# A change to a kernel

A Trainium2 kernel in raw Bass. Each change is traced through the code before it is run; then its result is given, and at the end why.

## The inputs

From the reference program:

~~~python
kernel_name = 'mk_adaln_d1_jaxref_r8_5e7944'
~~~

The reference program's inputs, by name, type and shape:

~~~text
L0_attn_x: float32 [16, 512, 128]
L0_attn_w_qkv: float32 [3072, 128]
L0_attn_w_out: float32 [128, 1024]
L0_ffn_Wqkv: float32 [384, 128]
L0_ffn_bqkv: float32 [384]
L0_ffn_Wo: float32 [128, 128]
L0_ffn_bo: float32 [128]
L0_ffn_g1: float32 [128]
L0_ffn_be1: float32 [128]
L0_ffn_g2: float32 [128]
L0_ffn_be2: float32 [128]
L0_ffn_Wg: float32 [8, 128]
L0_ffn_W1: float32 [8, 128, 512]
L0_ffn_b1: float32 [8, 512]
L0_ffn_W2: float32 [8, 512, 128]
L0_ffn_b2: float32 [8, 128]
L0_c: float32 [16, 128]
L0_wmod: float32 [128, 768]
~~~

## The kernel

This version passes the check below. Parts that the changes do not touch are left out, as marked.

~~~python
from contextlib import ExitStack
import concourse.bass as bass
from concourse import mybir
F32 = mybir.dt.float32
F32R = mybir.dt.float32r
BF = mybir.dt.bfloat16
I32 = mybir.dt.int32
U32 = mybir.dt.uint32
ALU = mybir.AluOpType
ACT = mybir.ActivationFunctionType
AX = mybir.AxisListType
P = 128
NB, T, C = 16, 512, 128
NH, G = 16, 8
NI = NB * G
NT = NB * T // P
NE, DF = 8, 512
NS = NT + NE
RW = 3 * C + 1
IX, XC, GC = C, C + 1, 2 * C + 1
STR = NB * T + P
OOB = 1 << 20
EPS = 1e-5
WK, NW = 96, T // 64
def program(nc, a, out, debug=None):
    x_d = a["x"].rearrange("(n p) c -> p n c", p=P)
    x1_d = nc.dram_tensor("x1_scratch", [T, NB, C], F32).ap()
    md_d = nc.dram_tensor("mod_scratch", [2, NB, 3 * C], F32).ap()
    xs_d = nc.dram_tensor("sorted_scratch", [NE * STR + NE * P, RW], F32).ap()
    top = ExitStack()
    with top:
        def sbt(ctx, name, shape, dt=F32):
            return ctx.enter_context(nc.sbuf_tensor(name, shape, dt))
        def sem(name):
            return top.enter_context(nc.semaphore(name))
        banks = [top.enter_context(nc.psum_tensor(f"bank{i}", [P, 512], F32)) for i in range(8)]
        ident = sbt(top, "ident", [P, P])
        identb = sbt(top, "identb", [P, P], BF)
        b1t = sbt(top, "b1t", [P, NE * 4])
        modp = sbt(top, "modp", [P, 3 * C])
        bc = sbt(top, "bc", [P, 6, C])
        wfa = sbt(top, "wfa", [P, 4 * C + NE + 3])
        con = sbt(top, "con", [P, 8 * NE + NS])
        rows = sbt(top, "rows", [P, NT], I32)
        trf = sbt(top, "trf", [P, 2 * P])
        bkf = sbt(top, "bkf", [P, P])
        s_l2 = sem("s_l2")
        s_pre = sem("a_pre")
        p1 = ExitStack()
        mod = sbt(p1, "mod", [P, NB, 3 * C])
        cos = sbt(p1, "cos", [P, T])
        sin = sbt(p1, "sin", [P, T])
# ... lines 53 to 57 left out
        zrow = sbt(p1, "zrow", [P, RW])
        xt = [sbt(p1, f"xt{n}", [P, 4, C]) for n in range(4)]
        hh = sbt(p1, "hh", [P, 4, C])
        xn = sbt(p1, "xn", [P, 4, C])
# ... lines 62 to 91 left out
        otl = [sbt(p1, f"otl{n}", [P, T], F32R) for n in range(2)]
        yt = sbt(p1, "yt", [P, T])
        x1 = [sbt(p1, f"x1{n}", [P, 4, C]) for n in range(2)]
        s_x = [sem(f"a_x{n}") for n in range(4)]
        s_ct = sem("a_ct")
# ... lines 97 to 125 left out
        s_xl = sem("a_xl")
        s_pj = sem("a_pj")
        s_rope = sem("a_rope")
        s_sw = [sem("a_sw0"), sem("a_sw1")]
        s_add = sem("a_add")
        s_sc = sem("a_sc")
        s_mx = sem("a_mx")
        s_exp = sem("a_exp")
        s_ri = sem("a_ri")
        s_nm = sem("a_nm")
        s_tr = sem("a_tr")
        s_te = sem("a_te")
        s_ve = sem("a_ve")
        s_vd = [sem(f"a_vd{n}") for n in range(4)]
        s_pv = sem("a_pv")
        s_ot = sem("a_ot")
        s_op = sem("a_op")
        s_y = sem("a_y")
        s_woh = sem("a_woh")
        s_wol = sem("a_wol")
        s_ol = sem("a_ol")
        s_yt = sem("a_yt")
        s_x1 = sem("a_xo")
        s_x1d = [sem("a_x1d0"), sem("a_x1d1")]
        PJ, SC, TR, OB, ACC = banks[0:2], banks[2:4], banks[4:6], banks[6], banks[7]
        LS, LE, LT, LV, LO, LY = 2, 3, 4, 5, 6, 9
        SLOTS = NI + LY
        plan = [("xn", 0)]
        for s in range(SLOTS):
            if s < NI:
                plan += [("rope", s, 0), ("rope", s, 1)]
            if s >= LY and (s - LY) % G == G - 1:
                plan.append(("yt", (s - LY) // G))
            if s < NI:
                if s % G == 6 and s // G + 1 < NB:
                    plan.append(("xn", s // G + 1))
                plan.append(("v", s))
        pj_use = {w: n for n, w in enumerate(plan)}
        def vd_count(n):
            return (32 if n % 4 == 3 else 48) * (n // 4 + 1)
        with nc.Block() as blk:
            @blk.sync
            def _(sp):
                def x_in(b):
                    sp.dma_start(xt[b % 4][:, :, :], x_d[:, 4 * b:4 * b + 4, :]).then_inc(s_x[b % 4], 16)
                x_in(0)
                sp.dma_start(ct[:, :], a["ct"]).then_inc(s_ct, 16)
                for n in range(2):
                    c = slice(384 * n, 384 * n + 384)
                    sp.dma_start(wmod[:, c], a["wmod"][:, c]).then_inc(s_wm[n], 16)
                    if n == 0:
                        sp.dma_start(ident[:, :], a["ident"]).then_inc(s_id, 16)
                for n in range(3):
                    c = slice(1024 * n, 1024 * n + 1024)
                    sp.dma_start(wf3[:, c], a["wqkv"][:, c]).then_inc(s_wf[n], 16)
                sp.dma_start(cos[:, :], a["cos"]).then_inc(s_cs, 16)
                sp.dma_start(sin[:, :], a["sin"]).then_inc(s_cs, 16)
                sp.dma_start(mf[:, :], a["masks"]).then_inc(s_mf, 16)
                for n in range(2):
                    sp.dma_start(x1[n][:, :, :], a["wo"][:, 4 * n:4 * n + 4, :]).then_inc(s_wo, 16)
                sp.dma_start(b1t[:, :], a["b1"]).then_inc(s_b1, 16)
                for b in range(1, 4):
                    x_in(b)
# ... lines 189 to 192 left out
                for b in range(2):
                    sp.dma_start(mod[:, b, :], md_d[0, b:b + 1, :].to_broadcast([P, 3 * C])).then_inc(s_md, 16)
                for s in range(SLOTS):
                    if s < NI:
                        sp.wait_ge(s_rope, 2 * s + 2)
                        if s >= 2:
                            sp.wait_ge(s_add, s - 1)
                        for k in range(4):
                            d, m = slice(32 * k, 32 * k + 32), slice(32 * (k ^ 1), 32 * (k ^ 1) + 32)
                            sp.dma_start(sw[s % 2][d, :, :], mm[s % 2][m, 1, :, :]).then_inc(s_sw[s % 2], 16)
                        half, j = divmod(s, 4)
                        v = vw[half % 2]
                        if half >= 2:
                            sp.wait_ge(s_pv, 4 * (half - 2) + 4)
                        else:
                            sp.wait_ge(s_zi, 1)
                            sp.wait_ge(s_wlo, 3)
                            sp.wait_ge(s_mk, 3)
                        sp.wait_ge(s_ve, s + 1)
                        sp.dma_start(v[32:96, 2 * j, :], vn[j][0:64, :]).then_inc(s_vd[j], 16)
                        sp.dma_start(v[0:96, 2 * j + 1, :], vn[j][32:128, :]).then_inc(s_vd[j], 16)
                        if j < 3:
                            sp.dma_start(v[0:32, 2 * j + 2, :], vn[j][96:128, :]).then_inc(s_vd[j], 16)
                    if s == NI - 8:
                        for dst, src in ((bc[:, :, :].rearrange("p a b -> p (a b)"), "bc"), (wfa, "fw"), (con, "con"),
                                         (rows, "rows"), (trf, "tri")):
                            sp.dma_start(dst[:, :], a[src]).then_inc(s_l2, 16)
                        sp.dma_start(bkf[:, :], a["blk"][:, 0:P]).then_inc(s_l2, 16)
                    if s == 0:
                        sp.wait_ge(s_gt, 14)
                        sp.dma_start(md_d[1], ms[:, 1, :]).then_inc(s_mp, 16)
                    if s % G == 3 and s // G + 2 < NB:
                        b = s // G + 2
                        sp.dma_start(mod[:, b, :], md_d[0, b:b + 1, :].to_broadcast([P, 3 * C])).then_inc(s_md, 16)
                    if s == NI - 7:
                        sp.wait_ge(s_mp, 32)
                        for r in range(P // NB):
                            sp.dma_start(modp[r * NB:(r + 1) * NB, :], md_d[1]).then_inc(s_mp, 16)
                    if s < NE:
                        sp.dma_start(xs_d[NE * STR + s * P:NE * STR + (s + 1) * P, :], zrow[:, :]).then_inc(s_pre, 16)
                    if s >= LY and (s - LY) % G == G - 1:
                        b = (s - LY) // G
                        sp.wait_ge(s_x1, b + 1)
                        sp.dma_start(x1_d.rearrange("(j p) b c -> b p j c", p=P)[b], x1[b % 2][:, :, :])\
                          .then_inc(s_x1d[b % 2], 16)
                        if b + 4 < NB:
                            x_in(b + 4)
                sp.wait_ge(s_x1d[0], 16 * (NB // 2))
                sp.wait_ge(s_x1d[1], 16 * (NB // 2))
                sp.wait_ge(s_pre, 16 * NE)
                sp.wait_ge(s_b1, 16)
                sp.wait_ge(s_mp, 32 + 16 * (P // NB))
            @blk.tensor
            def _(pe):
                def bank_of(w):
                    n = pj_use[w]
                    if n >= 2:
                        v = plan[n - 2]
                        if v[0] == "rope":
                            pe.wait_ge(s_rope, 2 * v[1] + v[2] + 1)
                        elif v[0] == "v":
                            pe.wait_ge(s_ve, v[1] + 1)
                        elif v[0] == "yt":
                            pe.wait_ge(s_y, v[1] + 1)
                        else:
                            pe.wait_ge(s_xl, v[1] + 1)
                    return PJ[n % 2]
                def to_columns(b):
                    dst = bank_of(("xn", b))
                    pe.wait_ge(s_xn, b + 1)
                    if b == 0:
                        pe.wait_ge(s_xr, 1)
                    for j in range(4):
                        ins = pe.transpose(dst[:, j * P:(j + 1) * P], xn[:, j, :], ident[:, :])
                    ins.then_inc(s_pj, 1)
                def values(n):
                    b, h, j = n // 8, n // 4 % 2, n % 4
                    o = 2048 + 512 * h
                    dst = bank_of(("v", n))
                    x0, x1_ = (t[b % 2][:, j * P:(j + 1) * P] for t in (xh, xl))
                    if n % 8 == 0:
                        pe.wait_ge(s_wlo, 3)
                        pe.wait_ge(s_xl, b + 1)
                    pe.matmul(dst[:, :], x0, wh[:, o:o + 512], start=True, stop=False)
                    pe.matmul(dst[:, :], x0, wl[:, o:o + 512], start=False, stop=False)
                    pe.matmul(dst[:, :], x1_, wh[:, o:o + 512], start=False, stop=True).then_inc(s_pj, 1)
                pe.wait_ge(s_si, 3)
                for n in range(2):
# ... lines 281 to 284 left out
                pe.wait_ge(s_gt, 2)
                pe.matmul(banks[4][:, 0:2 * C], ident[0:NB, 0:1].to_broadcast([NB, P]), ms[:, 0, 0:2 * C], start=True, stop=True)\
                    .then_inc(s_mb, 1)
                to_columns(0)
                for s in range(SLOTS):
                    if s < NI:
                        b, g = divmod(s, G)
                        if g == 0:
                            pe.wait_ge(s_xl, b + 1)
                        for j in range(2):
                            dst = bank_of(("rope", s, j))
                            o = j * NH * 64 + g * P
                            if s == 0:
                                pe.wait_ge(s_wlo, j + 1)
                            pe.matmul(dst[:, :], wh[:, o:o + P], xh[b % 2][:, :], start=True, stop=False)
                            pe.matmul(dst[:, :], wh[:, o:o + P], xl[b % 2][:, :], start=False, stop=False)
                            pe.matmul(dst[:, :], wl[:, o:o + P], xh[b % 2][:, :], start=False, stop=True).then_inc(s_pj, 1)
                    i = s - LO
                    if 0 <= i < NI:
                        b, g = divmod(i, G)
                        pe.wait_ge(s_ot, i + 1)
                        if i == 0:
                            pe.wait_ge(s_woh, 2)
                            pe.wait_ge(s_wol, 2)
                        if g == 0 and b:
                            pe.wait_ge(s_yt, b)
                        pe.matmul(ACC[:, :], woh[:, g, :], oth[i % 2][:, :], start=(g == 0), stop=False, skip_group_check=True)
                        pe.matmul(ACC[:, :], wol[:, g, :], oth[i % 2][:, :], start=False, stop=False, skip_group_check=True)
                        pe.wait_ge(s_ol, i + 1)
                        pe.matmul(ACC[:, :], woh[:, g, :], otl[i % 2][:, :], start=False, stop=(g == G - 1),
                                  skip_group_check=True).then_inc(s_op, 1)
                    i = s - LS
                    if 0 <= i < NI:
                        if i:
                            pe.wait_ge(s_mx, 2 * i)
                        pe.wait_ge(s_add, i + 1)
                        t = qk[i % 2]
                        for p in range(4):
                            for e in range(2):
                                w = 2 * p + e
                                for h in range(2):
                                    r = slice(64 * h, 64 * h + 64)
                                    ins = pe.matmul(SC[h][64 * e:64 * e + 64, p * WK:(p + 1) * WK],
                                                    t[r, 0, 32 + 64 * w:96 + 64 * w], t[r, 1, 64 * w:64 * w + WK],
                                                    start=True, stop=True, skip_group_check=True)
                        ins.then_inc(s_sc, 1)
                    i = s - LY
                    if 0 <= i < NI and i % G == G - 1:
                        b = i // G
                        dst = bank_of(("yt", b))
                        pe.wait_ge(s_yt, b + 1)
                        for j in range(4):
                            ins = pe.transpose(dst[:, j * P:(j + 1) * P], yt[:, j * P:(j + 1) * P], ident[:, :])
                        ins.then_inc(s_pj, 1)
                    if s < NI and s % G == 6 and s // G + 1 < NB:
                        to_columns(s // G + 1)
                    i = s - LV
                    if 0 <= i < NI:
                        half = i // 4
                        if i % 4 == 0:
                            for j in range(4):
                                pe.wait_ge(s_vd[j], vd_count(4 * half + j))
                        if i:
                            pe.wait_ge(s_ot, i)
                            pe.wait_ge(s_ol, i)
                        pe.wait_ge(s_te, 2 * i + 2)
                        for w in range(NW):
                            for h in range(2):
                                c = 128 * (i % 4) + 64 * h
                                ins = pe.matmul(OB[64 * h:64 * h + 64, 64 * w:64 * w + 64],
                                                vw[half % 2][:, w, c:c + 64], pT[i % 2][:, h, 64 * w:64 * w + 64],
                                                start=True, stop=True, skip_group_check=True)
                        ins.then_inc(s_pv, 1)
                    if s < NI:
                        values(s)
                    i = s - LT
                    if 0 <= i < NI:
                        pe.wait_ge(s_nm, i + 1)
                        if i == 0:
                            pe.wait_ge(s_hm, 2)
                        for h in range(2):
                            if i:
                                pe.wait_ge(s_te, 2 * i - 1 + h)
                            for p in range(4):
                                ins = pe.transpose(TR[h][0:WK, p * P:(p + 1) * P], pr[i % 2][:, h, p, :], ident[:, :])
                            ins.then_inc(s_tr, 1)
            @blk.vector
            def _(dve):
                n = [0]
                def link(ins):
                    n[0] += 1
                    ins.then_inc(s_dv, 1)
                    dve.wait_ge(s_dv, n[0])
                def layer_stats(b):
                    x = xt[b % 4]
                    dve.wait_ge(s_x[b % 4], 16 * (b // 4 + 1))
                    for j in range(4):
                        dve.bn_stats(st[:, j, :], x[:, j, :]).then_inc(s_st, 1)
                    dve.wait_ge(s_st, 8 * b + 4)
                    if b:
                        dve.wait_ge(s_hc, b)
                    for j in range(4):
                        dve.bn_aggr(mv[:, j, :], st[:, j, :]).then_inc(s_st, 1)
                def centre(b):
                    dve.wait_ge(s_ln, 2 * b + 2)
                    if b:
                        dve.wait_ge(s_xn, b)
                    for j in range(4):
                        ins = dve.tensor_scalar(hh[:, j, :], xt[b % 4][:, j, :], mv[:, j, 0:1], lnr[:, j:j + 1],
                                                ALU.subtract, ALU.mult)
                    ins.then_inc(s_hc, 1)
                def x_low(b):
                    dve.wait_ge(s_xh, b + 1)
                    dve.tensor_tensor(xl[b % 2][:, :], PJ[pj_use[("xn", b)] % 2][:, :], xh[b % 2][:, :].bitcast(F32),
                                      ALU.subtract).then_inc(s_xl, 1)
                layer_stats(0)
# ... lines 401 to 422 left out
                def w_low(k):
                    c = slice(1024 * k, 1024 * k + 1024)
                    dve.wait_ge(s_whi, k + 1)
                    if k == 0:
                        dve.scalar_tensor_tensor(out=wl[:, c], in0=wf3[:, c], scalar=-0.125, in1=wh[:, c].bitcast(F32),
                                                 op0=ALU.mult, op1=ALU.subtract).then_inc(s_wlo, 1)
                    else:
                        dve.tensor_tensor(wl[:, c], wf3[:, c], wh[:, c].bitcast(F32), ALU.subtract).then_inc(s_wlo, 1)
                centre(0)
                gates(0)
                dve.wait_ge(s_mb, 1)
                dve.wait_ge(s_hc, 1)
                dve.tensor_tensor(hh[:, :, :], hh[:, :, :], banks[4][:, C:2 * C].unsqueeze(1).to_broadcast([P, 4, C]), ALU.mult)\
                    .then_inc(s_hm, 1)
                dve.wait_ge(s_hm, 1)
                dve.tensor_tensor(hh[:, :, :], hh[:, :, :], banks[4][:, 0:C].unsqueeze(1).to_broadcast([P, 4, C]), ALU.add)\
                    .then_inc(s_hm, 1)
                dve.wait_ge(s_hm, 2)
# ... lines 441 to 454 left out
                dve.tensor_scalar(msk[0:64, 1, :], mf[0:64, 320:320 + WK], -1.0, None, ALU.mult).then_inc(s_mk, 1)
                dve.tensor_scalar(msk[64:128, :, :], mf[64:128, 384:384 + WK].unsqueeze(1).to_broadcast([64, 2, WK]),
                                  -1.0, None, ALU.mult).then_inc(s_mk, 1)
                dve.tensor_copy(identb[:, :], ident[:, :]).then_inc(s_mk, 1)
                layer_stats(1)
                for s in range(SLOTS):
                    for j in range(2):
                        if s < NI:
                            u = pj_use[("rope", s, j)]
                            dve.wait_ge(s_pj, u + 1)
                            if s == 0:
                                dve.wait_ge(s_cs, 32)
                            if s >= 2 and j == 0:
                                dve.wait_ge(s_add, s - 1)
                                dve.wait_ge(s_sw[s % 2], 64 * (s // 2))
                            dve.tensor_tensor(mm[s % 2][:, 0, j, :], PJ[u % 2][:, :], cos[:, :], ALU.mult)
                            dve.tensor_tensor(mm[s % 2][:, 1, j, :], PJ[u % 2][:, :], sin[:, :], ALU.mult)\
                                .then_inc(s_rope, 1)
                    i = s - LS
                    if 0 <= i < NI:
                        dve.wait_ge(s_sc, i + 1)
                        if i == 0:
                            dve.wait_ge(s_mk, 3)
                        if i >= 2:
                            dve.wait_ge(s_exp, 2 * i - 2)
                        for h in range(2):
                            for p in range(4):
                                ins = dve.tensor_tensor_reduce(ms_[i % 2][:, h, p, :], SC[h][:, p * WK:(p + 1) * WK],
                                                               msk[:, min(p, 1), :], 1.0, 3.0e38, ALU.add, ALU.min,
                                                               mn[i % 2][:, h, p:p + 1])
                            ins.then_inc(s_mx, 1)
                    if s % G == 6 and s // G + 1 < NB:
                        x_low(s // G + 1)
                    i = s - LO
                    if 0 <= i < NI and i % G == G - 1:
                        b = i // G
                        dve.wait_ge(s_op, i + 1)
                        if b:
                            dve.wait_ge(s_pj, pj_use[("yt", b - 1)] + 1)
                        dve.tensor_copy(yt[:, :], ACC[:, :]).then_inc(s_yt, 1)
                    i = s - LY
                    if 0 <= i < NI and i % G == G - 1:
                        b = i // G
                        u = pj_use[("yt", b)]
                        dve.wait_ge(s_pj, u + 1)
                        if b >= 2:
                            dve.wait_ge(s_x1d[b % 2], 16 * (b // 2))
                        dve.tensor_tensor(x1[b % 2][:, :, :], PJ[u % 2][:, :].rearrange("p (j c) -> p j c", j=4),
                                          mod[:, b:b + 1, 2 * C:].to_broadcast([P, 4, C]), ALU.mult).then_inc(s_y, 1)
                    i = s - LE
                    if 0 <= i < NI:
                        dve.wait_ge(s_exp, 2 * i + 2)
                        if i >= 2:
                            dve.wait_ge(s_nm, i - 1)
                        dve.reciprocal(ri[i % 2][:, :], sums[i % 2][:, :]).then_inc(s_ri, 1)
                    i = s - LV
                    if 0 <= i < NI:
                        dve.wait_ge(s_ot, i + 1)
                        if i >= 2:
                            dve.wait_ge(s_op, i - 1)
                        dve.tensor_tensor(otl[i % 2][:, :], OB[:, :], oth[i % 2][:, :].bitcast(F32), ALU.subtract)\
                            .then_inc(s_ol, 1)
                    if s in (2, 3):
                        m = s - 2
                        dve.wait_ge(s_woh, m + 1)
                        dve.tensor_tensor(wol[:, 4 * m:4 * m + 4, :], x1[m][:, :, :],
                                          woh[:, 4 * m:4 * m + 4, :].bitcast(F32), ALU.subtract).then_inc(s_wol, 1)
                    b, r = s // G + 1, s % G
                    if b < NB:
                        if r == 1:
                            centre(b)
                    if r == 7 and b + 1 < NB:
                        layer_stats(b + 1)
            @blk.gpsimd
            def _(pool):
# ... lines 530 to 532 left out
                def shape(b):
                    md = mod[:, b:b + 1, :]
                    pool.wait_ge(s_st, 8 * b + 8)
                    if b:
# ... lines 537 to 542 left out
                    pool.wait_ge(s_hc, b + 1)
                    pool.tensor_tensor(hh[:, :, :], hh[:, :, :], md[:, :, C:2 * C].to_broadcast([P, 4, C]), ALU.mult)\
                        .then_inc(s_hm, 1)
                    yield
                    pool.wait_ge(s_hm, 2 * b + 1)
                    pool.tensor_tensor(hh[:, :, :], hh[:, :, :], md[:, :, 0:C].to_broadcast([P, 4, C]), ALU.add)\
                        .then_inc(s_hm, 1)
                    yield
                def scale(b):
                    pool.wait_ge(s_sq, 4 * b + 4)
                    if b:
                        pool.wait_ge(s_xn, b)
                    pool.tensor_scalar(rms[:, :], ssq[:, :], 1.0 / C, 1e-6, ALU.mult, ALU.add).then_inc(s_rm, 1)
                    pool.wait_ge(s_rm, 2 * b + 1)
                    pool.tensor_tensor(rms[:, :], rms[:, :], nhalf[:, :], ALU.pow).then_inc(s_rm, 1)
# ... lines 558 to 569 left out
                sh = iter(())
                for s in range(SLOTS):
                    i = s - 1
                    if 0 <= i < NI:
                        pool.wait_ge(s_sw[i % 2], 64 * (i // 2 + 1))
                        if i >= 2:
                            pool.wait_ge(s_sc, i - 1)
                        pool.tensor_tensor(qk[i % 2][:, :, 32:], mm[i % 2][:, 0, :, :], sw[i % 2][:, :, :], ALU.add)\
                            .then_inc(s_add, 1)
                    i = s - LE
                    if 0 <= i < NI:
                        pool.wait_ge(s_ri, i + 1)
                        t = pr[i % 2][:, :, :, :].rearrange("p h w k -> p (h w) k")
                        pool.tensor_tensor(t, t, ri[i % 2][:, :].unsqueeze(2).to_broadcast([P, 8, WK]), ALU.mult)\
                            .then_inc(s_nm, 1)
                    b, r = s // G + 1, s % G
                    if b < NB:
                        if r == 0:
                            sh = shape(b)
                        if r < 3:
                            next(sh)
                        if r == 4:
                            scale(b)
                    i = s - LY
                    if 0 <= i < NI and i % G == G - 1:
                        b = i // G
                        pool.wait_ge(s_y, b + 1)
                        pool.tensor_tensor(x1[b % 2][:, :, :], x1[b % 2][:, :, :], xt[b % 4][:, :, :], ALU.add)\
                            .then_inc(s_x1, 1)
            @blk.scalar
            def _(act):
                def squares(b):
                    act.wait_ge(s_hm, 2 * b + 2)
                    if b:
                        act.wait_ge(s_rm, 2 * b - 1)
                    for j in range(4):
                        if b or j:
                            act.wait_ge(s_sq, 4 * b + j)
                        act.activation(sq[:, :], hh[:, j, :], ACT.Square, accum_out=ssq[:, j:j + 1]).then_inc(s_sq, 1)
                def scaled(b):
                    act.wait_ge(s_rm, 2 * b + 2)
                    if b:
                        act.wait_ge(s_pj, pj_use[("xn", b - 1)] + 1)
                    for j in range(4 if b else 2):
                        ins = act.activation(xn[:, j, :], hh[:, j, :], ACT.Copy, scale=rms[:, j:j + 1])
                    ins.then_inc(s_xn, 1)
                def x_high(b):
                    u = pj_use[("xn", b)]
                    act.wait_ge(s_pj, u + 1)
                    if b >= 2:
                        act.wait_ge(s_pj, pj_use[("rope", 8 * (b - 2) + 7, 1)] + 1)
                    act.activation(xh[b % 2][:, :], PJ[u % 2][:, :], ACT.Copy).then_inc(s_xh, 1)
                act.wait_ge(s_ct, 16)
                act.activation(ctw[:, 0, :], ct[:, :], ACT.Exp, scale=-1.0).then_inc(s_e, 1)
                for n in range(3):
                    c = slice(1024 * n, 1024 * n + 1024)
                    act.wait_ge(s_wf[n], 16)
                    act.activation(wh[:, c], wf3[:, c], ACT.Copy, scale=(-0.125, 1.0, 1.0)[n]).then_inc(s_whi, 1)
                scaled(0)
                x_high(0)
                for s in range(SLOTS):
                    i = s - LV
                    if 0 <= i < NI:
                        if i >= 2:
                            act.wait_ge(s_pv, i - 1)
# ... lines 635 to 637 left out
                    i = s - LE
                    if 0 <= i < NI:
                        for h in range(2):
                            act.wait_ge(s_mx, 2 * i + h + 1)
                            if i >= 2 and h == 0:
                                act.wait_ge(s_tr, 2 * (i - 2) + 2)
                                act.wait_ge(s_ri, i - 1)
# ... lines 645 to 648 left out
                            ins.then_inc(s_exp, 1)
                    if s % G == 6 and s // G + 1 < NB:
                        x_high(s // G + 1)
                    i = s - LV
                    if 0 <= i < NI:
                        act.wait_ge(s_pv, i + 1)
                        if i >= 2:
                            act.wait_ge(s_op, i - 1)
                        act.activation(oth[i % 2][:, :], OB[:, :], ACT.Copy).then_inc(s_ot, 1)
                    if s in (1, 2):
                        m = s - 1
                        act.wait_ge(s_wo, 32)
                        act.activation(woh[:, 4 * m:4 * m + 4, :], x1[m][:, :, :], ACT.Copy).then_inc(s_woh, 1)
                    b, r = s // G + 1, s % G
                    if s < NI:
                        u = pj_use[("v", s)]
                        act.wait_ge(s_pj, u + 1)
                        if s >= 4:
                            act.wait_ge(s_vd[s % 4], vd_count(s - 4))
                        else:
                            act.wait_ge(s_wlo, 3)
                        act.activation(vn[s % 4][:, :], PJ[u % 2][:, :], ACT.Copy).then_inc(s_ve, 1)
                    if b < NB:
                        if r == 3:
                            squares(b)
                        if r == 5:
                            scaled(b)
        p1.close()
        if debug == 1:
            return
        phase2(nc, a, out, top, sbt, sem, banks, x1_d, xs_d,
               (ident, identb, b1t, modp, bc, wfa, con, rows, trf, bkf, s_l2), debug)
def phase2(nc, a, out, top, sbt, sem, banks, x1_d, xs_d, keep, debug):
    ident, identb, b1t, modp, bc, wfa, con, rows, trf, bkf, s_l2 = keep
    NQ = NT // 4
    NR = 11
    rr = sbt(top, "rr", [P, 4 * NR, RW])
    w8 = con[:, 0:4 * NE].rearrange("p (j e) -> p j e", e=NE)
    ebase = con[:, 4 * NE:8 * NE].rearrange("p (j e) -> p j e", e=NE)
    steps = con[:, 8 * NE:]
    carry = sbt(top, "carry", [P, NE])
    slot = sbt(top, "slot", [P, NT], I32)
    w2 = sbt(top, "w2", [P, NE, 4, C])
    gcol = sbt(top, "gcol", [P, 3])
    s_sca = [sem(f"s_sca{n}") for n in range(4)]
    p2 = ExitStack()
    wf, wfo, wg, fb = wfa[:, 0:3 * C], wfa[:, 3 * C:4 * C], wfa[:, 4 * C:4 * C + NE], wfa[:, 4 * C + NE:]
    gg = sbt(p2, "gg", [P, 2, C])
    blk_m = sbt(p2, "blkm", [P, 4, 32], BF)
    trb = sbt(p2, "trb", [P, 2 * P], BF)
    nhalf = sbt(p2, "fnh", [P, 8])
    hc = [sbt(p2, f"hc{n}", [P, 4, C]) for n in range(2)]
    h2 = [sbt(p2, f"h2{n}", [P, 4, C]) for n in range(7)]
    hT = [sbt(p2, f"hT{n}", [P, 4 * P]) for n in range(2)]
    qT = [sbt(p2, f"fq{n}", [P, 4 * P]) for n in range(2)]
    kT = [sbt(p2, f"fk{n}", [P, 4 * P]) for n in range(2)]
    va = [sbt(p2, f"fv{n}", [P, 4, C]) for n in range(3)]
    mx = sbt(p2, "fmx", [P, 16])
# ... lines 707 to 764 left out
    X, RING = banks[0:4], banks[4:8]
    FIRST, LAST = -3, NQ + 6
    order = []
    for s in range(FIRST, LAST):
        order += [w for w in (("t1", s), ("q", s), ("k", s), ("rk", s - 6), ("pt", s - 2), ("v", s), ("t3", s - 5),
                              ("lg", s - 5), ("wo", s - 3)) if 0 <= w[1] < NQ]
    r_use = {w: n for n, w in enumerate(order)}
    emptied = {"t1": s_he, "q": s_qe, "k": s_ke, "pt": s_pe, "v": s_ve, "t3": s_ye, "lg": s_le, "wo": s_u, "rk": s_rkd}
    def ring(*w):
        return RING[r_use[w] % 4]
    def quad(v):
        return 0 <= v < NQ
    def norms(s):
        return 4 * len([v for v in range(FIRST, s + 1) if quad(v + 2) or quad(v - 4)])
# ... lines 779 to 789 left out
    NG = 8
# ... lines 791 to 801 left out
    NX, NF = NR, 4
# ... lines 803 to 823 left out
    s_hx = sem("s_hx")
    s_m2 = sem("s_m2")
    s_b2b = sem("s_b2b")
    s_ux = sem("s_ux")
    s_zx = sem("s_zx")
    s_fin = [sem(f"s_fin{n}") for n in range(NF)]
    TY, HB, MB = banks[0:2], banks[2:4], banks[4:8]
    NQX = NS // 4
    def expert_words(eng):
        return nc.values_load_multi_w_load_instructions(pki[0:1, :], [eng], min_val=0, max_val=NE ** NG - 1)[1]
    def expert(words, t):
        return (words[t // NG] >> (3 * (t % NG))) & (NE - 1)
    def quad_rows(u):
        k = 4 * (u % NR)
        return rr[:, k:k + 4, :]
    with nc.Block() as blk:
        @blk.sync
        def _(sp):
            for u in range(NQ):
                if u >= 3:
                    sp.wait_ge(s_b1, 8 * (u - 2))
                if u >= NR:
                    sp.wait_ge(s_sca[(u - NR) % 4], 64 * ((u - NR) // 4 + 1))
                    sp.wait_ge(s_cn, u - NR + 1)
                src = x1_d[32 * u:32 * u + 32].rearrange("(k t) b c -> (t b) k c", k=4)
                sp.dma_start(quad_rows(u)[:, :, XC:XC + C], src).then_inc(s_xq[u % 3], 16)
                if 3 <= u < NR + 3:
                    sp.wait_ge(s_po, 5)
                    sp.dma_start(quad_rows(u - 3)[:, :, GC:GC + C], gg[:, 0:1, :].to_broadcast([P, 4, C])).then_inc(s_fl[(u - 3) % 2], 16)
                if u == 3:
                    for e in range(2):
                        sp.dma_start(w1s[e][:, :], a["W1"][:, e * DF:(e + 1) * DF]).then_inc(s_ws[e], 16)
                if u == 6:
                    sp.dma_start(w2[:, :, :, :], a["W2"]).then_inc(s_l3, 16)
                    sp.dma_start(b2r[:, :], a["b2"]).then_inc(s_l3, 16)
            sp.wait_ge(s_pz, 2)
            sp.wait_ge(s_pad, 1)
            for e in range(NE // 2):
                row = sp.value_load(padi[0:1, e:e + 1], min_val=0, max_val=NE * STR - P)
                sp.dma_start(xs_d[bass.ds(row, P), :], pad[:, :]).then_inc(s_pd, 16)
            sp.wait_ge(s_pd, 16 * NE)
            for n in range(4):
                sp.wait_ge(s_sca[n], 16 * NT // 4)
            sp.wait_ge(s_te, 1)
            for q in range(NQX):
                if q >= NX:
                    sp.wait_ge(s_fin[(q - NX) % NF], 64 * ((q - NX) // NF + 1))
                for k in range(4):
                    row = sp.value_load(offi[0:1, 4 * q + k:4 * q + k + 1], min_val=0, max_val=NE * (STR + P) - P)
                    sp.dma_start(xs[q % NX][:, k, :], xs_d[bass.ds(row, P), :]).then_inc(s_xs[q % NX], 16)
        @blk.gpsimd
        def _(pool):
# ... lines 876 to 883 left out
            pool.memset(pad[:, IX:IX + 1].bitcast(I32), OOB).then_inc(s_pz, 1)
            pool.wait_ge(s_l2, 16 * 6)
            for n in range(2):
                pool.tensor_tensor(gg[:, n, :], modp[:, 2 * C:], bc[:, 2 + n, :], ALU.mult).then_inc(s_po, 1)
            pool.wait_ge(s_po, 5)
            n = 0
            for s in range(FIRST, LAST):
# ... lines 891 to 908 left out
                if quad(u):
                    x = quad_rows(u)[:, :, XC:XC + C]
                    pool.wait_ge(s_cn, u + 1)
                    pool.tensor_tensor(x, x, gg[:, 1:2, :].to_broadcast([P, 4, C]), ALU.add).then_inc(s_c0, 1)
                u = s - 1
                if quad(u):
                    pool.wait_ge(s_ri, u + 1)
                    t = pp[u % 2][:, :, :].rearrange("p h (j k) -> p (h j) k", j=4)
                    pool.tensor_tensor(t, t, ri[u % 2][:, :].unsqueeze(2).to_broadcast([P, 16, 32]), ALU.mult)\
                        .then_inc(s_nm, 1)
                u = s - 6
# ... lines 920 to 931 left out
            def scatter(w, k):
                pool.indirect_dma_start(out=out[:, :], out_offset=bass.IndirectOffsetOnAxis(
                    ap=xs[w % NX][:, k, IX:IX + 1].bitcast(U32), axis=0), in_=ox[w % 3][:, k, :], in_offset=None,
                    bounds_check=NB * T - 1, oob_is_err=False).then_inc(s_fin[w % NF], 16)
# ... lines 936 to 954 left out
        def _(pe):
            def bank(*w):
                n = r_use[w]
                if n >= 4:
                    kind, v = order[n - 4]
                    pe.wait_ge(emptied[kind], v + 1)
                return RING[n % 4]
            pe.wait_ge(s_l2, 16 * 6)
            pe.transpose(X[0][:, 0:P], bc[:, 0, :], ident[:, :])
            pe.transpose(X[0][:, P:2 * P], bc[:, 1, :], ident[:, :])
            pe.transpose(X[0][:, 2 * P:3 * P], bc[:, 4, :], ident[:, :]).then_inc(s_eo, 1)
            pe.wait_ge(s_do, 7)
            pe.wait_ge(s_ao, 1)
            for s in range(FIRST, LAST):
                u = s
                if quad(u):
                    pe.wait_ge(s_h2, 2 * u + 2)
                    dst = bank("t1", u)
                    for j in range(4):
                        ins = pe.transpose(dst[:, j * P:(j + 1) * P], h2[u % 7][:, j, :], ident[:, :])
                    ins.then_inc(s_r, 1)
                u = s - 1
# ... lines 977 to 1063 left out
            def turn(r):
                q, k = divmod(r, 2)
                pe.wait_ge(s_xs[q % NX], 64 * (q // NX + 1))
                if r >= 2:
                    pe.wait_ge(s_yl, r - 1)
                for h in range(2):
                    ins = pe.transpose(TY[r % 2][:, h * P:(h + 1) * P], xs[q % NX][:, 2 * k + h, 0:C], ident[:, :])
                ins.then_inc(s_ty, 1)
            def up(t, e):
                r, h = divmod(t, 2)
                pe.wait_ge(s_yl, r + 1)
                if t >= 2:
                    pe.wait_ge(s_hx, t - 1)
                y0, y1 = (y[r % 2][:, h * P:(h + 1) * P] for y in (yh, yl))
                for c in range(4):
                    o = HB[t % 2][:, c * P:(c + 1) * P]
                    pe.matmul(o, w1h[:, bass.ds(e * DF + c * P, P)], y0, start=True, stop=False)
                    pe.matmul(o, w1h[:, bass.ds(e * DF + c * P, P)], y1, start=False, stop=False)
                    ins = pe.matmul(o, w1l[:, bass.ds(e * DF + c * P, P)], y0, start=False, stop=True)
                ins.then_inc(s_hm, 1)
            def down(t, e):
                q, k = divmod(t, 4)
                pe.wait_ge(s_hx, t + 1)
                if t >= 4:
                    pe.wait_ge(s_b2b, t - 3)
                for c in range(4):
                    ins = pe.matmul(MB[k][:, 0:C], hx[t % 3][:, c, :],
                                    w2f[:, bass.ds(e * DF + c * C, C)], start=(c == 0), stop=(c == 3))
                ins.then_inc(s_m2, 1)
# ... lines 1093 to 1199 left out
            def high(r):
                act.wait_ge(s_ty, r + 1)
                if r >= 2:
                    act.wait_ge(s_hm, 2 * (r - 1))
                act.activation(yh[r % 2][:, :], TY[r % 2][:, 0:2 * P], ACT.Copy).then_inc(s_yh, 1)
# ... lines 1205 to 1219 left out
        def _(dve):
            def stats(src, k, u, m, done):
                if u:
                    dve.wait_ge(done, 8 * u)
                for j in range(4):
                    dve.bn_stats(st[k][:, j, :], src[:, j, :]).then_inc(done, 1)
                dve.wait_ge(done, 8 * u + 4)
                for j in range(4):
                    dve.bn_aggr(m[:, k, j, :], st[k][:, j, :]).then_inc(done, 1)
            def prepare():
                dve.wait_ge(s_l2, 16 * 6)
                dve.tensor_tensor(modp[:, 0:C], modp[:, 0:C], bc[:, 4, :], ALU.add).then_inc(s_do, 1)
                for g in range(4):
                    r = slice(32 * g, 32 * g + 32)
                    dve.tensor_copy(blk_m[r, :, :], bkf[r, r].unsqueeze(1).to_broadcast([32, 4, 32])).then_inc(s_do, 1)
                dve.tensor_copy(trb[:, :], trf[:, :]).then_inc(s_do, 1)
                dve.tensor_copy(carry[:, :], ebase[:, 0, :]).then_inc(s_do, 1)
            dve.wait_ge(s_po, 3)
            for s in range(FIRST, LAST):
# ... lines 1239 to 1267 left out
                if quad(u):
# ... lines 1269 to 1276 left out
                    dve.wait_ge(s_do, 1)
                    dve.tensor_tensor(v, v, modp[:, 0:C].unsqueeze(1).to_broadcast([P, 4, C]), ALU.add).then_inc(s_h2, 1)
                u = s - 1
                if quad(u):
# ... lines 1281 to 1339 left out
                if s == 9:
                    dve.wait_ge(s_l3, 32)
                    b2e = b2r[:, :].rearrange("p (e c) -> p e c", e=NE)
                    dve.tensor_tensor(b2e, b2e, bc[:, 1:2, :].to_broadcast([P, NE, C]), ALU.add).then_inc(s_b2a, 1)
            n = [0]
            def link(ins):
                n[0] += 1
                ins.then_inc(s_rt, 1)
                dve.wait_ge(s_rt, n[0])
# ... lines 1349 to 1373 left out
            def low(r):
                dve.wait_ge(s_yh, r + 1)
                if r >= 2:
                    dve.wait_ge(s_hm, 2 * (r - 1))
                dve.tensor_tensor(yl[r % 2][:, :], TY[r % 2][:, 0:2 * P], yh[r % 2][:, :], ALU.subtract)\
                    .then_inc(s_yl, 1)
# ... lines 1380 to 1434 left out
def _tables():
# ... lines 1436 to 1450 left out
    blk = np.tile(blk, (1, 4)).astype(np.float32)
    tri = (np.arange(P)[:, None] < np.arange(P)[None, :]).astype(np.float32)
    con = np.concatenate([np.tile(8.0 - np.arange(NE, dtype=np.float32), (P, 4)),
                          np.tile(float(STR) * np.arange(NE, dtype=np.float32), (P, 4)),
                          128.0 * np.arange(NS)[None, :] + np.arange(P)[:, None]], 1)
    p, n = np.arange(P)[:, None], np.arange(NT)[None, :]
    rows = ((p % NB) * T + 8 * n + p // NB).astype(np.int32)
# ... lines 1458 to 1477 left out
def kernel(**inputs):
# ... lines 1479 to 1485 left out
    args = {k: nc.dram_tensor(f"in_{k}", v.shape, _mybir.dt.from_np(v.dtype), kind="ExternalInput").ap()
            for k, v in data.items()}
    out = nc.dram_tensor("out_0", (NB * T, C), _mybir.dt.float32, kind="ExternalOutput").ap()
# ... lines 1489 to 1492 left out
~~~

## The check

Each version is built for the chip and then run in the instruction-level simulator with its race detector on. The run must end, and the outputs must be finite and agree with the reference within bounds. A version can fail by a data race, a semaphore race, a deadlock, NaN or inf, wrong values, a read of memory that it has not written, or a refusal by the build. The simulator fills memory that was never written with NaN and refuses most reads of bytes that still belong to an earlier tile.

## Change 1, to the kernel above

~~~diff
--- before.py
+++ after.py
@@ -147,6 +147,7 @@
         s_yt = sem("a_yt")
         s_x1 = sem("a_xo")
         s_x1d = [sem("a_x1d0"), sem("a_x1d1")]
+        s_xe = sem("a_xe")
         PJ, SC, TR, OB, ACC = banks[0:2], banks[2:4], banks[4:6], banks[6], banks[7]
         LS, LE, LT, LV, LO, LY = 2, 3, 4, 5, 6, 9
         SLOTS = NI + LY
@@ -232,9 +233,14 @@
                         sp.dma_start(xs_d[NE * STR + s * P:NE * STR + (s + 1) * P, :], zrow[:, :]).then_inc(s_pre, 16)
                     if s >= LY and (s - LY) % G == G - 1:
                         b = (s - LY) // G
+                        dst = x1_d.rearrange("(j p) b c -> b p j c", p=P)[b]
                         sp.wait_ge(s_x1, b + 1)
-                        sp.dma_start(x1_d.rearrange("(j p) b c -> b p j c", p=P)[b], x1[b % 2][:, :, :])\
-                          .then_inc(s_x1d[b % 2], 16)
+                        if b + 1 < NB:
+                            sp.dma_start(dst, x1[b % 2][:, :, :]).then_inc(s_x1d[b % 2], 16)
+                        else:
+                            sp.dma_start(dst[:, 0:1, :], x1[b % 2][:, 0:1, :]).then_inc(s_x1d[b % 2], 16)
+                            sp.wait_ge(s_x1, b + 2)
+                            sp.dma_start(dst[:, 1:, :], x1[b % 2][:, 1:, :]).then_inc(s_xe, 16)
                         if b + 4 < NB:
                             x_in(b + 4)
                 sp.wait_ge(s_x1d[0], 16 * (NB // 2))
@@ -334,6 +340,9 @@
                         dst = bank_of(("yt", b))
                         pe.wait_ge(s_yt, b + 1)
                         for j in range(4):
+                            if b + 1 == NB and j == 1:
+                                ins.then_inc(s_pj, 1)
+                                pe.wait_ge(s_yt, b + 2)
                             ins = pe.transpose(dst[:, j * P:(j + 1) * P], yt[:, j * P:(j + 1) * P], ident[:, :])
                         ins.then_inc(s_pj, 1)
                     if s < NI and s % G == 6 and s // G + 1 < NB:
@@ -491,7 +500,11 @@
                         dve.wait_ge(s_op, i + 1)
                         if b:
                             dve.wait_ge(s_pj, pj_use[("yt", b - 1)] + 1)
-                        dve.tensor_copy(yt[:, :], ACC[:, :]).then_inc(s_yt, 1)
+                        if b + 1 < NB:
+                            dve.tensor_copy(yt[:, :], ACC[:, :]).then_inc(s_yt, 1)
+                        else:
+                            dve.tensor_copy(yt[:, 0:P], ACC[:, 0:P]).then_inc(s_yt, 1)
+                            dve.tensor_copy(yt[:, P:], ACC[:, P:]).then_inc(s_yt, 1)
                     i = s - LY
                     if 0 <= i < NI and i % G == G - 1:
                         b = i // G
@@ -499,8 +512,18 @@
                         dve.wait_ge(s_pj, u + 1)
                         if b >= 2:
                             dve.wait_ge(s_x1d[b % 2], 16 * (b // 2))
-                        dve.tensor_tensor(x1[b % 2][:, :, :], PJ[u % 2][:, :].rearrange("p (j c) -> p j c", j=4),
-                                          mod[:, b:b + 1, 2 * C:].to_broadcast([P, 4, C]), ALU.mult).then_inc(s_y, 1)
+                        if b + 1 < NB:
+                            dve.tensor_tensor(x1[b % 2][:, :, :], PJ[u % 2][:, :].rearrange("p (j c) -> p j c", j=4),
+                                              mod[:, b:b + 1, 2 * C:].to_broadcast([P, 4, C]), ALU.mult).then_inc(s_y, 1)
+                        else:
+                            for n, j in enumerate((slice(0, 1), slice(1, 4))):
+                                dve.wait_ge(s_pj, u + 1 + n)
+                                dve.tensor_tensor(x1[b % 2][:, j, :], PJ[u % 2][:, :].rearrange("p (j c) -> p j c", j=4)[:, j, :],
+                                                  mod[:, b:b + 1, 2 * C:].to_broadcast([P, j.stop - j.start, C]),
+                                                  ALU.mult).then_inc(s_y, 1)
+                                dve.wait_ge(s_y, b + 1 + n)
+                                dve.tensor_tensor(x1[b % 2][:, j, :], x1[b % 2][:, j, :], xt[b % 4][:, j, :], ALU.add)\
+                                    .then_inc(s_x1, 1)
                     i = s - LE
                     if 0 <= i < NI:
                         dve.wait_ge(s_exp, 2 * i + 2)
@@ -591,7 +614,7 @@
                         if r == 4:
                             scale(b)
                     i = s - LY
-                    if 0 <= i < NI and i % G == G - 1:
+                    if 0 <= i < NI and i % G == G - 1 and i + 1 < NI:
                         b = i // G
                         pool.wait_ge(s_y, b + 1)
                         pool.tensor_tensor(x1[b % 2][:, :, :], x1[b % 2][:, :, :], xt[b % 4][:, :, :], ALU.add)\
@@ -677,9 +700,9 @@
         if debug == 1:
             return
         phase2(nc, a, out, top, sbt, sem, banks, x1_d, xs_d,
-               (ident, identb, b1t, modp, bc, wfa, con, rows, trf, bkf, s_l2), debug)
+               (ident, identb, b1t, modp, bc, wfa, con, rows, trf, bkf, s_l2, s_xe), debug)
 def phase2(nc, a, out, top, sbt, sem, banks, x1_d, xs_d, keep, debug):
-    ident, identb, b1t, modp, bc, wfa, con, rows, trf, bkf, s_l2 = keep
+    ident, identb, b1t, modp, bc, wfa, con, rows, trf, bkf, s_l2, s_xe = keep
     NQ = NT // 4
     NR = 11
     rr = sbt(top, "rr", [P, 4 * NR, RW])
@@ -845,6 +868,8 @@
                 if u >= NR:
                     sp.wait_ge(s_sca[(u - NR) % 4], 64 * ((u - NR) // 4 + 1))
                     sp.wait_ge(s_cn, u - NR + 1)
+                if u == 4:
+                    sp.wait_ge(s_xe, 16)
                 src = x1_d[32 * u:32 * u + 32].rearrange("(k t) b c -> (t b) k c", k=4)
                 sp.dma_start(quad_rows(u)[:, :, XC:XC + C], src).then_inc(s_xq[u % 3], 16)
                 if 3 <= u < NR + 3:
~~~

### Trace

1. The diff in order.
 - It allocates a new semaphore, `s_xe`.
 - Sync queue: the store of batch 15 is cut into j=0 (on `s_x1d[1]`) and j=1..3 (on `s_xe`), with waits on `s_x1` of 16 and 17.
 - Tensor queue: in `("yt", 15)` an extra `s_pj` increment follows j=0, then a wait for `s_yt` of 17.
 - Vector queue: the ACC copy for b=15 is cut into columns 0:128 and 128:512, with two `s_yt` increments.
 - Vector queue: the gate multiply for b=15 is cut the same way, and the residual add joins it, incrementing `s_x1`.
 - Pool queue: the residual add for i=127 is dropped.
 - Phase 2: `s_xe` is passed in, and sync waits for it before the u=4 load of `x1_d`.

2. Slots for the last batch. NI=128 and LY=9, so SLOTS=137. For b=15, i=127. The copy runs at s=133 (LO=6), the transposes and multiply at s=136, the last slot. `plan` ends with `("yt", 15)`, since at s=136 no rope, xn or v entry is added. Let u be its index.

3. Does the extra `s_pj` increment shift a later count? Every earlier use has one increment, so the count is u before j=0, u+1 after it and u+2 after j=3. No later entry in `plan` exists, and `bank_of` does not wait on `s_pj`. No count is disturbed. In the Python, `ins` still holds the j=0 transpose when `if b + 1 == NB and j == 1:` runs, so the increment is attached to the right instruction.

4. `s_yt`. Batches 0 to 14 give 15, the first half copy makes it 16, the second 17. The tensor queue waits `pe.wait_ge(s_yt, b + 1)` = 16 before j=0 and `b + 2` = 17 before j=1. `yt[:, 0:P]` is what j=0 reads, and `yt[:, P:]` feeds j=1..3. The other user, `pe.wait_ge(s_yt, b)` at g==0, reaches at most 15. Closed.

5. `s_y` and `s_x1`. `s_y` is 15 before and becomes 16 and 17; `dve.wait_ge(s_y, b + 1 + n)` asks for 16 and 17, so the in-place add follows its multiply. `s_x1` has 15 increments from the pool queue and two from the vector queue. Could sync's wait for 16 be met by 14 from pool and two from vector? Pool's 15th is issued at s=128. Pool's `s_nm` increment for i=127 comes later, at s=131, on a queue the Trainium skill's PSUM page calls strict FIFO. The tensor queue waits for that `s_nm`, then probabilities, values, projection and `s_op` lead to the copy at s=133. Both vector increments therefore follow pool's 15th. The semaphore is sound.

6. Operands of the moved add. `xt[3]` holds batch 15; the vector queue waited for its load in `layer_stats(15)`. `x1[1]` is free because `dve.wait_ge(s_x1d[b % 2], 16 * (b // 2))` asks 112, the total after batches 1 to 13. The shapes are `[P, 1, C]` and `[P, 3, C]` on all operands. `mod[:, 15, 2C:]` is read by the same queue as before. The multiply has one PSUM input and the add none, which is legal.

7. `s_x1d[1]`. Batches 1,3,..,13 give 112 and the j=0 part gives 128, which is 16 * (NB // 2), the closing wait. `s_xe` reaches 16. The closing list does not wait for `s_xe`, so phase 2 may begin with that DMA in flight.

8. DRAM side of step 7. j=0 fills tokens 0..127 of batch 15. Phase 2 loads `x1_d[32 * u:32 * u + 32]`, so u=0..3 covers tokens 0..127, and u=4 starts at 128, behind `sp.wait_ge(s_xe, 16)`. The DRAM reads are ordered.

9. SBUF side of step 7. `p1.close()` frees `x1[1]` while the `s_xe` DMA may still be reading it. Phase 2 places `rr`, `w2` and the p2 buffers over the freed range. Does one of them cover `x1[1][:, 1:, :]` and get written before u=4? `x1[1]` is the last printed p1 tensor, so it lies high; the p1 and p2 allocations in between are left out. The hazard is open, and its overlap cannot be formed from the printed lines.

10. PSUM side of the split. The four transposes all write `dst = bank_of(("yt", b))`, one bank `PJ[u % 2]`: j=0 in columns 0:128, j=1..3 in columns 128:512. Before the change the vector queue read the bank only after the increment on j=3. Now it runs `dve.wait_ge(s_pj, u + 1 + n)` with n=0, satisfied by j=0, and then reads `PJ[u % 2]` columns 0:128. Does anything hold back j=1..3 until that read ends? The tensor queue's only wait there is `pe.wait_ge(s_yt, b + 2)`, which is met by the second half copy.

11. Timing of that pair. The vector queue's order is copy of 0:P, copy of P:, then the multiply at n=0. The first copy's increment lets j=0 run during the second copy. When the second copy ends, `s_yt` becomes 17, which releases j=1..3; at that same point the vector queue is free to start the n=0 multiply, its `s_pj` wait already or nearly met. Both are released by the same event, and neither waits for the other. All 128 partitions take part, so every quadrant is shared.

12. Do disjoint columns save it? The Trainium skill's PSUM page says that a TensorE write and a VectorE read in the same bank and quadrant collide even at disjoint columns; a bank is guarded as a whole. The columns differ, but the bank does not. Elsewhere the code keeps to whole-bank order: `dve.wait_ge(s_ot, i + 1)` orders even two reads of OB. This new pair breaks that order.

13. Remaining places. No cycle arises: the tensor queue waits only on vector copies issued before the multiply, and sync waits on increments that come without it. The arithmetic is unchanged, and dropping the pool add loses only a wait on `s_y` that the vector queue now makes itself.

14. Weighing. Counts, operands and DRAM order close. The unguarded freed `x1[1]` is possible but depends on unseen addresses. The vector read of `PJ[u % 2]` against the transposes j=1..3 into the same bank has no order on any schedule and overlaps on the natural one. The forecast is a PSUM bank conflict at batch 15 at the end of phase 1.

Verdict before the run: it fails with a data race (chance of passing: 22 in 100).

### Result

The version failed with a data race.

~~~text
PsumBankConflict: PSUM bank conflict (core 0): PE WRITE(bank1) and the earlier DVE READ(bank1) both use PSUM bank 1, partitions 0-31, and nothing orders them: the earlier instruction is DVE instruction #3095 and engine PE is only synchronized with DVE instructions through #3094.
Prior Instruction I-13788 : DVE TensorTensor wait:S[a_pj]>=416 out=[dt.float32@x11_set:[[512, 128], [1, 128]]] in=[dt.float32@bank1_set:[[512, 128], [1, 128]], dt.float32@mod_set+6016:[[6144, 128], [1, 128]]] op=AluOpType.mult  update:S[a_y]++1
Current Instruction I-10265 :  PE Matmult wait:S[a_yt]>=17 out=[dt.float32@bank1_set+128:[[512, 128], [1, 128]]] in=[dt.float32@ident_set:[[128, 128], [1, 128]], dt.float32@yt_set+128:[[512, 128], [1, 128]]] start_tensor_calc=True stop_tensor_calc=True is_transpose=True tile_size=(128, 128) tile_position=(0, 0) 
~~~

## Trying a fix

Steps 10 to 12 found this fault. The `S[a_pj]>=416` multiply is the n=0 half, with u = 415 and so bank 1, and the `S[a_yt]>=17` transpose is j=1, writing from column 128. The tensor queue must also wait for the multiply's own increment, `s_y` of 16.

~~~diff
--- before.py
+++ after.py
@@ -344,4 +344,5 @@
                                 ins.then_inc(s_pj, 1)
                                 pe.wait_ge(s_yt, b + 2)
+                                pe.wait_ge(s_y, b + 1)
                             ins = pe.transpose(dst[:, j * P:(j + 1) * P], yt[:, j * P:(j + 1) * P], ident[:, :])
                         ins.then_inc(s_pj, 1)
~~~

The multiply at n=0 raises `s_y` to 16 when its bank read is done, so j=1..3 now follow that read. It needs only j=0's `s_pj`, hence no cycle, and the increment to 17 follows 16 on one queue. The early store of j=0 stays. The open risk is step 9: the freed `x1[1]` under the `s_xe` store, which rests on unseen allocations and may have been hidden by this fault. Chance of passing: 70 in 100.

The patched version passed the check.

The run confirms that the wait for `s_y` of 16 closes the conflict without a deadlock; the patched version was not run on a chip. It cures the fault and keeps the early store of j=0. It gives up the overlap of transposes j=1..3 with the n=0 multiply. "must also wait" is too strong: those transposes could instead go to `PJ[0]`, whose last user `("yt", 14)` has been read by then.

## Why change 1 failed

The Trainium skill's PSUM page gives the rule: two engines on one bank and quadrant collide even at disjoint columns, and colliding reads mostly get wrong data. Before the change one `s_pj` increment followed all four transposes, so the vector read began only after the last write to the bank. A chip is harmed whenever the accesses overlap; the failing version was not run on one.

The trace in hindsight. Steps 10 to 12 decided it and hold. Step 5 has one false value: "at s=131" for the pool's `s_nm` of i=127. `LE` is 3, so the slot is 130; it still follows 128, and the conclusion stands.

Step 9's doubt, the freed `x1[1]` under the `s_xe` store, rested on left-out allocations. The patched version keeps those lines, and the check accepted it, so no second fault was hidden there in the simulator. The printed lines still do not show whether a phase 2 buffer covers those bytes.

To carry over. When a PSUM hand-over is cut so that the reader starts before the last write to the bank, check that the remaining writes wait for that read, or go to another free bank or to quadrants that the read does not touch; disjoint columns do not separate two engines.
